# A change to a kernel

A Trainium2 kernel in raw Bass. Each change is traced through the code before it is run; then its result is given, and at the end why.

## The inputs

The reference program's inputs, by name, type and shape:

~~~text
x: float32 [8, 128, 256]
ctx_2048: float32 [8, 128, 256]
mask_Bx1x2048_bf1: bool [8, 1, 256]
mask_BxS2_ik0: int32 [8, 128]
mask_BxS2_bf1: bool [8, 128]
L0_xattn_Wq: float32 [128, 128]
L0_xattn_bq: float32 [128]
L0_xattn_Wk: float32 [128, 128]
L0_xattn_bk: float32 [128]
L0_xattn_Wv: float32 [128, 128]
L0_xattn_bv: float32 [128]
L1_xattn_q_w: float32 [256, 256]
L1_xattn_q_b: float32 [256]
L1_xattn_kv_w: float32 [256, 512]
L1_xattn_kv_b: float32 [512]
L1_xattn_out_w: float32 [256, 256]
L1_xattn_out_b: float32 [256]
L1_xattn_postnorm_w: float32 [256]
L1_xattn_mlp_w1: float32 [256, 1024]
L1_xattn_mlp_b1: float32 [1024]
L1_xattn_mlp_w2: float32 [1024, 256]
L1_xattn_mlp_b2: float32 [256]
L2_xattn_ln1_scale: float32 [256]
L2_xattn_ln1_offset: float32 [256]
L2_xattn_wq1: float32 [256, 2048]
L2_xattn_bq1: float32 [2048]
L2_xattn_wk1: float32 [256, 2048]
L2_xattn_bk1: float32 [2048]
L2_xattn_wv1: float32 [256, 2048]
L2_xattn_bv1: float32 [2048]
L2_xattn_wo1: float32 [2048, 256]
L2_xattn_bo1: float32 [256]
L2_xattn_bias_k1: float32 [1, 1, 16, 128]
L2_xattn_bias_v1: float32 [1, 1, 16, 128]
L2_xattn_ln2_scale: float32 [256]
L2_xattn_ln2_offset: float32 [256]
L2_xattn_wq2: float32 [256, 2048]
L2_xattn_bq2: float32 [2048]
L2_xattn_wk2: float32 [256, 2048]
L2_xattn_bk2: float32 [2048]
L2_xattn_wv2: float32 [256, 2048]
L2_xattn_bv2: float32 [2048]
L2_xattn_wo2: float32 [2048, 256]
L2_xattn_bo2: float32 [256]
L2_xattn_bias_k2: float32 [1, 1, 16, 128]
L2_xattn_bias_v2: float32 [1, 1, 16, 128]
L2_xattn_ln_mlp_scale: float32 [256]
L2_xattn_ln_mlp_offset: float32 [256]
L2_xattn_w_fc1: float32 [256, 1024]
L2_xattn_b_fc1: float32 [1024]
L2_xattn_w_fc2: float32 [1024, 256]
L2_xattn_b_fc2: float32 [256]
L3_xattn_ln1_w: float32 [256]
L3_xattn_ln1_b: float32 [256]
L3_xattn_q_w: float32 [256, 256]
L3_xattn_q_b: float32 [256]
L3_xattn_k_w: float32 [256, 256]
L3_xattn_k_b: float32 [256]
L3_xattn_v_w: float32 [256, 256]
L3_xattn_v_b: float32 [256]
L3_xattn_cproj_w: float32 [256, 256]
L3_xattn_cproj_b: float32 [256]
L3_xattn_ln2_w: float32 [256]
L3_xattn_ln2_b: float32 [256]
L3_xattn_fc_w: float32 [256, 1024]
L3_xattn_fc_b: float32 [1024]
L3_xattn_proj_w: float32 [1024, 256]
L3_xattn_proj_b: float32 [256]
~~~

## The kernel

This version passes the check below. Parts that the changes do not touch are left out, as marked.

~~~python
from contextlib import ExitStack
import numpy as np
import concourse.bass as bass
from concourse import mybir
F32 = mybir.dt.float32
F32R = mybir.dt.float32r
U8 = mybir.dt.uint8
I32 = mybir.dt.int32
ACT = mybir.ActivationFunctionType
ALU = mybir.AluOpType
AX = mybir.AxisListType
P = 128
B = 8
D = 256
KT = D // P
H = 16
DK2 = 128
PAIRS = H // 2
FF = 4 * D
FT = FF // P
GT = FT + 2
PACK = 1024
MASKED = -float(2 ** 100)
Q0_SCALE = 8 ** -0.5
Q2_SCALE = DK2 ** -0.5
PACKS = ["L0w0"]
for _n in (["L0sel", "L1att", "L1sel", "L1w1_", "L1w2_", "L3sel"] + [f"L2p{i}_" for i in range(2 * PAIRS)]
           + ["L2w1_", "L2w2_", "L3att", "L3w1_", "L3w2_"]):
    PACKS += [_n + "0", _n + "1"]
STORED_AT = {n: i for i, n in enumerate(PACKS)}
PACKS = [n for n in PACKS if not n.startswith(("L3sel", "L0w"))]
PACK_AT = {n: i for i, n in enumerate(PACKS)}
PARTS = 4
HI_AT = {}
# ... lines 35 to 37 left out
COLS = {}
# ... lines 39 to 43 left out
NCOLS = sum(w for _, w in COLS.values())
ROWS = ["L0v", "L1v", "L1o", "L1b2", "L2bo1", "L2bo2", "L2b2", "L3v", "L3o", "L3b2"]
ROW_SET = 5
ATT = {
    "L1": dict(iters=4, keys=256, units=2, key_tiles=2, stack_a=2, stack_d=1),
    "L3": dict(iters=4, keys=128, units=1, key_tiles=1, stack_a=2, stack_d=1),
}
STEPS = 4
AFFINE = {"L1r": ("L1w", None), "L2n1": ("L2lw1", "L2lb1"), "L2n2": ("L2lw2", "L2lb2"), "L2nm": ("L2mw", "L2mb"),
          "L3n1": ("L3lw", "L3lb"), "L3nm": ("L3mw", "L3mb")}
T_LAG = 3
PROBS = 4
WO_LATE = 5 - T_LAG
TE_ACT = {"L1": 2, "L3": 2}
L0_STEPS = 4 * B
L0_UNITS = 4 * L0_STEPS
L0_LAG = 9
L0_STACKS = 4
L0_BLOCKS = 5
L0_PTS = 12
L1_START = 140
COVER = {("R", 54): 7, ("R", 125): 10, ("R", 126): 4, ("R", 127): 11}
SEAM_COVER = {("nT", "L2nm", 0): 5, ("nT", "L2nm", 2): 6, ("pq", "L3", 0): 6, ("S", "L3", 2): 9}
LATE = {"L1": ("dq", "dk", "w", "nT"),
        "L3": ("dq", "dk", "pq", "pk", "OUT", "WO", "dv", "w", "nT")}
GROUPS = {"L1r": ((0, 1, 2), (3,)), "L2n1": ((0, 1, 2), (3,)), "L2n2": ((0, 1), (2, 3)), "L2nm": ((0, 1), (2, 3)),
          "L3n1": ((0, 1, 2), (3,)), "L3nm": ((0, 1), (2, 3))}
NORMS = ["ctx", "lat", "L1r", "L2n1", "L2n2", "L2nm", "L3n1", "L3nm"]
def first_order():
    at = {}
    def put(tick, *e, st="L0"):
        at.setdefault(tick, []).append((st, *e))
# ... lines 76 to 133 left out
def att_order(ph):
    c = ATT[ph]
    U = c["units"]
    per_step = 2 * U
    per_it = STEPS * per_step
    total = c["iters"] * per_it
# ... lines 140 to 142 left out
    after = {"L1": "L1r", "L3": "L3nm"}[ph]
    more = {}
    def put(u, *e):
        more.setdefault(u, []).append(e)
# ... lines 147 to 169 left out
        for _, e, k in dense:
            yield (e, 0, k)
    for _, e, k in prep:
        yield (e, 0, k)
    if ph == "L3":
        yield ("nT", "L3n1", 1)
    for u in range(total + T_LAG + 4):
        s, r = divmod(u, per_step)
        if u < total:
            yield ("S", u)
        w = u - T_LAG - 2
        if ph == "L3" and 0 <= u - T_LAG < total:
            yield ("T", u - T_LAG)
        if w >= 0 and w < total and w % U == U - 1:
            yield ("PV", w // U)
            if w % per_it == per_it - 1:
                yield ("OUT", w // per_it)
        if ph == "L1" and 0 <= u - T_LAG < total:
            yield ("T", u - T_LAG)
        for it in range(c["iters"]):
            if w == (it + 1) * per_it + ((WO_LATE if ph == "L3" else 1) if it + 1 < c["iters"] else 0):
                yield ("WO", it)
        if u < total:
            for at, e, k in prep:
                if r == at and s + 1 < c["iters"] * STEPS:
                    yield (e, s + 1, k)
            for at, e, k in dense:
                it, o = divmod(u - at, per_it)
                if o == 0 and it >= 0 and it + 1 < c["iters"]:
                    yield (e, it + 1, k)
        yield from more.get(u, [])
def dense_at(ph, it, e, k):
    order = {"L1": [("dk", 0), ("dq", 0), ("dk", 1)], "L3": [("dk", 0), ("dq", 0)]}[ph]
    return len(order) * it + order.index((e, k)) + 1
BANKED = ("dq", "dk", "dv", "pq", "pk", "pp", "P2", "N", "OUT", "WO", "nT")
# ... lines 205 to 219 left out
def first_keys(p):
    return [("k", p, hd, ch) for hd in range(2) for ch in range(2)]
def unit(g):
    p, r = divmod(g, 8)
    return (r % 2, r // 2) if p % PAIRS == PAIRS - 1 else divmod(r, 4)
def scored(hh):
    p, hd = divmod(hh, 2)
    return 8 * p + (7 + hd if p % PAIRS == PAIRS - 1 else 4 * hd + 4)
def gathered(p, b2):
    return 8 * p + (2 * b2 + 2 if p % PAIRS == PAIRS - 1 else 4 + b2 + 1)
# ... lines 230 to 232 left out
        last = p % PAIRS == PAIRS - 1
# ... lines 234 to 310 left out
        after = {"L1": "L2n1", "L2": "L3n1"}[name]
        yield ("nS", after, 0)
        yield ("nX", after, 0)
    keys = first_keys(0)
# ... lines 315 to 341 left out
QK_AT = {}
for _n, _e in enumerate(e for e in [*mlp_order("L1"), *wide_order()] if e[0] in ("q", "k")):
    QK_AT[_e] = _n + 1
def build(nc, x, ctx_in, mask_t, mask_s2, mask_s3, packs, cols, rows, l2rows, inds, ident_in, out):
    stack = ExitStack()
    with stack:
        def sb(name, shape, dt=F32):
            return stack.enter_context(nc.sbuf_tensor(name, shape, dt))
        def sem(name):
            return stack.enter_context(nc.semaphore(name))
        ps = stack.enter_context(nc.psum_tensor("ps", [P, 8, 512], F32))
        S_BANK, T_BANK, O_BANK, J_BANK = 0, 2, 4, 6
        SCORE_BANKS = {"L1": (0, 1), "L3": (0, 1)}
        OUT_BANKS = {"L1": (4, 5), "L3": (4, 5)}
        L0_S, L0_X, L0_O = (0, 1, 5), (2, 3), 4
        X = sb("X", [P, B, D])
        XH = sb("XH", [P, B, D])
        wraw = sb("wraw", [P, 2, PACK])
        ident = sb("ident", [P, P])
# ... lines 361 to 363 left out
        prob, probT = pt[:, 8:12, :], pt[:, 5:8, :]
        nmax = sb("nmax", [P, 4, 4])
        psums = sb("psums", [P, 4, 4])
        prec = sb("prec", [P, 4, 4])
# ... lines 368 to 371 left out
        nm = sb("nm", [P, 3, 2, 4])
# ... lines 373 to 382 left out
        fs = sb("fs", [P, 10264])
        rs = sb("rs", [P, 15360], F32R)
        def carve(t, at, shape):
            n = int(np.prod(shape))
            names = "abcdef"[:len(shape)]
            kw = {c: k for c, k in zip(names[1:], shape[1:])}
            v = t[:, at:at + n]
            if len(shape) > 1:
                v = v.rearrange(f"p ({' '.join(names)}) -> p {' '.join(names)}", **kw)
            return v, at + n
        def carve2(t, at, shape):
            h, at = carve(t, at, shape)
            l, at = carve(t, at, shape)
            return [h, l], at
# ... lines 397 to 399 left out
        awA, _ = carve2(rs, A1, [4, KT, D])
# ... lines 401 to 409 left out
        kb2, _ = carve(rs, A3, [2, 4, D])
        kbd = [kb2[:, i, :, :] for i in range(2)] + [kb3[:, i, :, :] for i in range(3)]
        aw = {"L1": awA, "L3": awA}
        qs, o = carve(rs, A2, [2, 512])
        dq, o = carve2(rs, o, [2, D])
        dk, o = carve2(rs, o, [2, 512])
        uu, o = carve2(rs, o, [2, 2, P])
        assert o <= 13312
        mk = ht[1][:, :, :, :].rearrange("p f b n -> p (f b n)")
        vt, o = carve(fs, 0, [2, 2, 2, H, 32])
        va, o2 = carve(fs, 0, [2, 2, H, 32])
        nat, o2 = carve(fs, o2, [2, 2, 2, P])
        pv, o2 = carve(fs, o2, [2, 2 * D])
        assert o2 <= o
        ms, o = carve(fs, o, [2, B, D])
        xqk, o = carve(fs, o, [2, D])
        w0, o = carve(fs, o, [3, P])
        msq, o = carve(fs, o, [D])
        assert o <= 10264
        pw = [carve2(rs, A1, [4, 512])[0], carve2(rs, A0, [4, 512])[0]]
        cc, o = carve2(rs, A2, [2, B, P])
        assert o <= 13312
        qT, o = carve(fs, 0, [3, B, P])
        kT, o = carve(fs, o, [3, B, P + 1])
        v2, o = carve(fs, o, [2, B, 2, P])
        assert o <= 10264
        def first_layer(k0, k1):
            return [[t[:, i * FF:(i + 1) * FF] for t in (k0, k1)] for i in range(2)]
        def span(at):
            return carve(rs, at, [2 * FF])[0]
# ... lines 440 to 444 left out
        gfA, _ = carve(fs, 8704, [2, 512])
        gfB, _ = carve(fs, 6168, [2, 512])
# ... lines 447 to 462 left out
        vzero = sem("values_zeroed")
# ... lines 464 to 468 left out
        dch = sem("vector_chain")
        out_done = sem("output_written")
        A = {ph: {n: sem(f"{ph}_{n}") for n in ["hi", "dense", "stA", "stD", "vals", "sm", "mx", "ex", "rc", "nm", "tm", "teA", "teD",
                                                "pm", "oeA", "mask", "oeD", "done"]} for ph in ATT}
        Z = {n: sem(f"L0_{n}") for n in ("mask", "xq", "dense", "st", "sm", "mx", "nl", "s2", "zero", "xm", "ex", "vd", "vals", "pm",
# ... lines 474 to 476 left out
        L = {n: sem(f"L2_{n}") for n in ("qk", "v", "sm", "mx", "ex", "rc", "nm", "tm", "teA", "teD", "pm", "ch", "cl", "acc")}
        M = {m: {n: sem(f"{m}_{n}") for n in ("gelu", "lo", "dn", "out")} for m in ("L1m", "L2m", "L3m")}
        N = {n: {k: sem(f"{n}_{k}") for k in (["hi", "lo"] if n in ("ctx", "lat") else ["stat", "sq", "xh", "a", "lo"])}
             for n in NORMS}
        block = stack.enter_context(nc.Block())
        def C(name, i=0):
            return col[:, COLS[name][0] + i:COLS[name][0] + i + 1]
        def R(name):
            return row[:, ROWS.index(name) % ROW_SET, :]
        def copied(eng, ph, i):
            n = TE_ACT[ph]
            if i % n == 0:
                eng.wait_ge(A[ph]["teA"], i // n + 1)
            else:
                eng.wait_ge(A[ph]["teD"], i - i // n)
        def dense_keys(ph, part, it, m):
            return dk[part][:, m // 2, :] if ph == "L1" else dk[part][:, m // 2, (it % 2) * D:(it % 2 + 1) * D]
        def rows_moved(eng, ph, s):
            before = 0 if ph == "L1" else 6 * 2 * STEPS + 2 * 4
            eng.wait_ge(ks_in[s % 2], 16 * (before + 6 * (s // 2 + 1) + 2 * (s // STEPS + 1)))
        def key_block(s, j):
            r = slice(32 * j, 32 * j + 32)
            return kbd[s % L0_BLOCKS][r, j, :].bitcast(F32), qk[r, s % L0_STACKS, D:2 * D].bitcast(F32)
        def taken(eng, name):
            n = PACK_AT[name]
            eng.wait_ge(w_lo[n % 2], n // 2 + 1)
        def loaded(eng, name):
            n = PACK_AT[name]
            eng.wait_ge(l_in[n % 2], 16 * (n // 2 + 1))
        def scaled(k):
            return XH[:, 2 * k:2 * k + 2, :].rearrange("p q d -> p (q d)")
        def pack_dst(name, part, parts):
            half = int(name[-1])
            base = name[:-1]
# ... lines 511 to 523 left out
            def both_inputs(b0, b1, s):
                sp.dma_start(X[:, b0:b1, :], x[b0:b1].rearrange("b p d -> p b d")).then_inc(s, 16)
                sp.dma_start(XH[:, b0:b1, :], ctx_in[b0:b1].rearrange("b p d -> p b d")).then_inc(s, 16)
            def more_inputs(g):
                both_inputs(max(2 * g, 1), 2 * g + 2, x_in[g])
            def key_blocks(s):
                sp.wait_ge(Z["st"], s + 1)
                if s < L0_BLOCKS:
                    sp.wait_ge(Z["zero"], s + 1)
                else:
                    sp.wait_ge(Z["xm"], 4 * (s - L0_BLOCKS) + 4)
                for j in range(2 if s == 0 else 4):
                    sp.dma_start(*key_block(s, j)).then_inc(kb_in[s % 2], 16)
# ... lines 537 to 559 left out
            def pack(n):
                if n >= 2:
                    sp.wait_ge(w_lo[n % 2], n // 2)
                sp.dma_start(wraw[:, n % 2, :], packs[STORED_AT[PACKS[n]]]).then_inc(l_in[n % 2], 16)
# ... lines 564 to 618 left out
        def _(pe):
            filled = [0]
            freed_by = [[], []]
            def j_bank():
                i = filled[0] % 2
                for s, v in freed_by[i]:
                    pe.wait_ge(s, v)
                return ps[:, J_BANK + i, :]
            def j_full(last, *frees):
                last.then_inc(jm, 1)
                freed_by[filled[0] % 2] = frees
                filled[0] += 1
            def three(dst, w, m, start, stop):
                nc.tensor.matmul(dst, w[0], m[1], start=start, stop=False)
                nc.tensor.matmul(dst, w[1], m[0], start=False, stop=False)
                return nc.tensor.matmul(dst, w[0], m[0], start=False, stop=stop)
            def both(f):
                return [f(0), f(1)]
            def fill(bank, n):
                for _ in range(n):
                    nc.tensor.matmul(bank[:, 0:P], ident[:, :], ident[:, :], start=True, stop=True)
            def cover(*at):
                if at in SEAM_COVER:
                    fill(ps[:, T_BANK, :], SEAM_COVER[at])
# ... lines 643 to 661 left out
            def dense(ph, e, it, k, a):
# ... lines 663 to 668 left out
                W = lambda kind, f, t: both(lambda i: aw[ph][i][:, kind, f, t * P:(t + 1) * P])
# ... lines 670 to 718 left out
            def att(ph, e, i, *k):
                c, a = ATT[ph], A[ph]
                U, KTL = c["units"], c["key_tiles"]
# ... lines 722 to 730 left out
                elif e == "S":
# ... lines 732 to 737 left out
                    if i >= n:
                        pe.wait_ge(a["ex"], i - n + 1)
                    elif ph == "L1":
                        pe.wait_ge(Z["mx"], L0_UNITS)
                    bank = ps[:, SCORE_BANKS[ph][i % n], :]
                    if ph == "L1":
                        if r == 1:
                            rows_moved(pe, ph, s)
                        last = nc.tensor.matmul(bank, qs[:, s % 2, k * D + im * P:k * D + (im + 1) * P],
                                                ks[ph][s % 2][:, (2 * k + im) * 512:(2 * k + im + 1) * 512], start=True, stop=True)
                    else:
                        for g in range(2):
                            if r == 0 and g == 1:
                                rows_moved(pe, ph, s)
                            last = nc.tensor.matmul(bank[:, g * D:(g + 1) * D], qs[:, s % 2, g * D + im * P:g * D + (im + 1) * P],
                                                    ks[ph][s % 2][:, (2 * g + im) * D:(2 * g + im + 1) * D], start=True, stop=True)
                    last.then_inc(a["sm"], 1)
                elif e == "T":
                    pe.wait_ge(a["nm"], i + 1)
                    if i >= 2:
                        copied(pe, ph, i - 2)
                    elif ph == "L1":
                        pe.wait_ge(Z["ex"], L0_UNITS)
                    for k in range(4):
                        last = nc.tensor.transpose(ps[:, T_BANK + i % 2, k * P:(k + 1) * P], prob[:, i % PROBS, k * P:(k + 1) * P],
                                                   ident[:, :])
                    last.then_inc(a["tm"], 1)
                elif e == "PV":
                    it, r = divmod(i, 2 * STEPS)
                    m, im = divmod(r, 2)
                    u1 = (i + 1) * U - 1
                    for u in range(u1 - U + 1, u1 + 1):
                        copied(pe, ph, u)
                    if m == 0:
                        pe.wait_ge(a["vals"], 2 * it + im + 1 if ph == "L1" else it + 1)
                        n = len(OUT_BANKS[ph])
                        if it >= n and im == 0:
                            pe.wait_ge(a["oeD"], it - n + 1)
                        elif ph == "L1" and im == 0:
                            pe.wait_ge(Z["pv"], L0_STEPS // 2)
                    bank = ps[:, OUT_BANKS[ph][it % len(OUT_BANKS[ph])], im * D:(im + 1) * D]
                    begin = m == 0 and im == 0
                    for t in range(KTL):
                        for q in range(4):
                            slot = (i * U + q // nh) % 3
                            c0 = ((q % nh) * KTL + t) * P
                            last = nc.tensor.matmul(bank[32 * q:32 * q + 32, (m // 2) * P:(m // 2 + 1) * P],
                                                    vt[:, it % 2, im, t, 4 * m + q, :], probT[:, slot, c0:c0 + P],
                                                    start=begin and t == 0, stop=m % 2 == 1 and t == KTL - 1,
                                                    skip_group_check=True)
                    last.then_inc(a["pm"], 1)
                elif e == "WO":
                    pe.wait_ge(a["oeD"], i + 1)
                    bank = j_bank()
                    for im in range(2):
# ... lines 793 to 909 left out
            def warm(n):
                for _ in range(n):
                    nc.tensor.matmul(ps[:, L0_O, 0:D], w0[:, 0, :], X[:, 0, :], start=True, stop=True)
# ... lines 913 to 1022 left out
        def _(act):
            taken = [0]
            def j_take():
                j = taken[0]
                taken[0] += 1
                act.wait_ge(jm, j + 1)
                return ps[:, J_BANK + j % 2, :]
            def j_skip():
                taken[0] += 1
            def take(name, part=0, parts=PARTS):
                if name not in HI_AT:
                    return
                loaded(act, name)
                n = PACK_AT[name]
                at = part * (PACK // PARTS)
                nc.scalar.copy(pack_dst(name, part, parts)[0], wraw[:, n % 2, at:at + parts * (PACK // PARTS)])\
                  .then_inc(w_hi[n % 2], parts)
            def norm_step(e, name, k):
                n = N[name]
                affine = AFFINE.get(name)
                if e == "nS":
                    act.wait_ge(n["stat"], k + 1)
                    g = slice(2 * GROUPS[name][k][0], 2 * GROUPS[name][k][-1] + 2)
                    nc.scalar.activation(sd[:, 1, g], sd[:, 0, g], ACT.Sqrt,
                                         bias=eps[:, 1:2] if name == "L1r" else eps[:, 0:1]).then_inc(n["sq"], 1)
                if e != "nT":
                    return
# ... lines 1050 to 1061 left out
            def att(ph, e, i, *k):
# ... lines 1063 to 1073 left out
                elif e == "dk" and ph == "L1":
                    nc.scalar.activation(dk[0][:, k[0], :], j_take(), ACT.Identity, bias=C("L1k", k[0])).then_inc(a["hi"], 1)
                elif e in ("dq", "dk"):
                    bank = j_take()
# ... lines 1078 to 1081 left out
                elif e == "pq":
                    if i >= 2:
                        act.wait_ge(a["sm"], 2 * U * (i - 1))
                    bank = j_take()
                    nc.scalar.activation(qs[:, i % 2, :], bank, ACT.Identity, bias=C("ones1")).then_inc(a["stA"], 1)
                elif e == "pk":
                    if i >= 2:
# ... lines 1089 to 1091 left out
                    bank = j_take()
                    n = 2 * c["keys"]
                    src = bank[0:64, 0:n].rearrange("p (m n) -> p m n", m=2)
                    dst = ks[ph][i % 2][0:64, 0:2 * n].rearrange("p (m h n) -> p m h n", m=2, h=2)
                    nc.scalar.copy(dst[:, :, 0, :], src).then_inc(a["stA"], 1)
                elif e == "S":
                    act.wait_ge(a["mx"], i + 1)
                    if i >= PROBS:
                        act.wait_ge(a["tm"], i - PROBS + 1)
                    elif ph == "L1":
                        act.wait_ge(Z["pm"], L0_STEPS // 2 - 1)
                    for h in range(nh):
                        last = nc.scalar.activation(prob[:, i % PROBS, h * keys:(h + 1) * keys],
                                                    ps[:, SCORE_BANKS[ph][i % len(SCORE_BANKS[ph])], h * keys:(h + 1) * keys], ACT.Exp,
                                                    bias=nmax[:, i % 4, h:h + 1], accum_out=psums[:, i % 4, h:h + 1])
                    last.then_inc(a["ex"], 1)
                elif e == "T":
                    if i % TE_ACT[ph] == 0:
                        act.wait_ge(a["tm"], i + 1)
                        if i >= 3:
                            act.wait_ge(a["pm"], (i - 3) // U + 1)
                        elif ph == "L1":
                            act.wait_ge(Z["pm"], L0_STEPS // 2)
                        nc.scalar.copy(probT[:, i % 3, :], ps[:, T_BANK + i % 2, :]).then_inc(a["teA"], 1)
                elif e == "OUT":
                    act.wait_ge(a["pm"], 2 * STEPS * (i + 1))
                    bank = ps[:, OUT_BANKS[ph][i % len(OUT_BANKS[ph])], :]
                    if i > 0:
                        act.wait_ge(a["done"], i)
                    nc.scalar.copy(uu[0].rearrange("p m t n -> p (m t n)"), bank).then_inc(a["oeA"], 1)
            def wide(order):
                for e in order:
                    if e[0] in ("nS", "nX", "nT"):
                        norm_step(*e)
                    elif e[0] in ("q", "k"):
                        kind, p, hd, ch = e
                        layer, hh = p // PAIRS, 2 * p + hd
                        h = hh % H
                        bank = j_take()
# ... lines 1131 to 1150 left out
                    elif e[0] == "S":
                        g = e[1]
                        act.wait_ge(L["mx"], g + 1)
                        if g >= PROBS:
                            act.wait_ge(L["tm"], g - PROBS + 1)
                        for k in range(2):
                            last = nc.scalar.activation(prob[:, g % PROBS, k * D:k * D + P + 1], ps[:, S_BANK + g % 2, k * D:k * D + P + 1],
                                                        ACT.Exp, bias=nmax[:, g % 4, k:k + 1], accum_out=psums[:, g % 4, k:k + 1])
                        last.then_inc(L["ex"], 1)
                    elif e[0] == "T":
                        g = e[1]
                        if g % 2 == 0:
                            act.wait_ge(L["tm"], g + 1)
                            if g >= 3:
                                act.wait_ge(L["pm"], g - 2)
                            nc.scalar.copy(probT[:, g % 3, 0:D], ps[:, T_BANK, 0:D]).then_inc(L["teA"], 1)
                    elif e[0] == "PV":
                        g = e[1]
                        p = g // 8
                        hd, b2 = unit(g)
                        act.wait_ge(L["pm"], g + 1)
                        if p >= 1:
                            act.wait_ge(L["acc"], 4 * (p - 1) + b2 + 1)
# ... lines 1174 to 1261 left out
        def _(dve):
            taken = [0]
            links = [0]
            def link(ins):
                links[0] += 1
                ins.then_inc(dch, 1)
                dve.wait_ge(dch, links[0])
            def j_take():
                j = taken[0]
                taken[0] += 1
                dve.wait_ge(jm, j + 1)
                return ps[:, J_BANK + j % 2, :]
            def j_skip():
                taken[0] += 1
            def f32(ap):
                return ap.bitcast(F32)
# ... lines 1278 to 1292 left out
            def stats(src, k, s, v, name):
                dve.wait_ge(s, v)
                for b in (2 * k, 2 * k + 1):
                    last = nc.vector.bn_stats(st6[:, b, :], src[:, b, :])
                if k in (GROUPS[name][0][-1], B // 2 - 1):
                    link(last)
# ... lines 1299 to 1359 left out
            def att(ph, e, i, *k):
# ... lines 1361 to 1363 left out
                total = c["iters"] * STEPS * 2 * U
                def reciprocal(u):
                    dve.wait_ge(a["ex"], u + 1)
                    if u >= 4:
                        dve.wait_ge(a["nm"], u - 3)
                    nc.vector.reciprocal(prec[:, u % 4, 0:nh], psums[:, u % 4, 0:nh]).then_inc(a["rc"], 1)
                if e == "w":
                    take(i, *k)
# ... lines 1372 to 1375 left out
                elif e == "dk" and ph == "L1":
                    bank = j_take()
                    dve.wait_ge(a["hi"], dense_at(ph, i, e, k[0]))
                    nc.vector.scalar_tensor_tensor(dk[1][:, k[0], :], bank, C("L1k", k[0]), f32(dk[0][:, k[0], :]),
                                                   ALU.add, ALU.subtract).then_inc(a["dense"], 1)
                elif e in ("dq", "dk"):
                    bank = j_take()
                    dve.wait_ge(a["hi"], dense_at(ph, i, e, k[0]))
                    for t in range(2):
                        hi, lo = [dq[p][:, t, :] if e == "dq" else dense_keys(ph, p, i, 2 * t) for p in range(2)]
                        last = nc.vector.scalar_tensor_tensor(lo, bank[:, t * D:(t + 1) * D], C(ph + e[1], t),
                                                              f32(hi), ALU.add, ALU.subtract)
                    last.then_inc(a["dense"], 1)
                elif e == "dv":
                    if i == 0:
                        dve.wait_ge(vzero, {"L1": 2, "L3": 3}[ph])
                    bank = j_take()
                    for s in range(2):
                        im, t = (k[0], s) if ph == "L1" else (s, 0)
                        src = bank[:, s * D:(s + 1) * D].rearrange("p (t e q d) -> p e t q d", t=2, e=2, q=4)
                        bias = R(ph + "v").rearrange("p (t e q d) -> p e t q d", t=2, e=2, q=4)
                        dst = vt[:, i % 2, im, t, :, :].rearrange("p (t e q) c -> p e t q c", t=2, e=2)
                        for half in range(2):
                            last = nc.vector.tensor_tensor(dst[:, half, :, :, 16 * half:16 * half + 16], src[:, half], bias[:, half],
                                                           ALU.add)
                    last.then_inc(a["vals"], 1)
                elif e == "pq":
                    j_skip()
                elif e == "pk":
                    if i >= 2:
                        dve.wait_ge(a["sm"], 2 * U * (i - 1))
                    else:
                        dve.wait_ge(g_setup, 2 + i if ph == "L1" else 4 + i)
                    bank = j_take()
                    n = 2 * c["keys"]
                    src = bank[64:128, 0:n].rearrange("p (m n) -> p m n", m=2)
                    dst = ks[ph][i % 2][64:128, 0:2 * n].rearrange("p (m h n) -> p m h n", m=2, h=2)
                    nc.vector.tensor_copy(dst[:, :, 1, :], src).then_inc(a["stD"], 1)
                elif e == "S":
                    dve.wait_ge(a["sm"], i + 1)
                    nc.vector.tensor_reduce(nmax[:, i % 4, 0:nh], ps[:, SCORE_BANKS[ph][i % len(SCORE_BANKS[ph])], :].rearrange("p (h n) -> p h n", h=nh),
                                            AX.X, ALU.max, negate=True).then_inc(a["mx"], 1)
                    if i >= 1:
                        reciprocal(i - 1)
                    if i == total - 1:
                        reciprocal(i)
                elif e == "T":
                    if i % TE_ACT[ph]:
                        dve.wait_ge(a["tm"], i + 1)
                        if i >= 3:
                            dve.wait_ge(a["pm"], (i - 3) // U + 1)
                        elif ph == "L1":
                            dve.wait_ge(Z["pm"], L0_STEPS // 2)
                        nc.vector.tensor_copy(probT[:, i % 3, :], ps[:, T_BANK + i % 2, :]).then_inc(a["teD"], 1)
                elif e == "OUT":
                    dve.wait_ge(a["oeA"], i + 1)
                    nc.vector.tensor_tensor(uu[1].rearrange("p m t n -> p (m t n)"), ps[:, OUT_BANKS[ph][i % len(OUT_BANKS[ph])], :],
                                            f32(uu[0].rearrange("p m t n -> p (m t n)")), ALU.subtract).then_inc(a["oeD"], 1)
                elif e == "WO":
                    bank = j_take()
                    dve.wait_ge(ybias, 4 * (0 if ph == "L1" else 5) + i + 1)
                    dst = (XH if ph == "L1" else X)[:, 2 * i:2 * i + 2, :]
                    nc.vector.tensor_tensor(dst, bank.rearrange("p (b n) -> p b n", b=2), dst, ALU.add).then_inc(a["done"], 1)
                    stats(XH if ph == "L1" else X, i, a["done"], i + 1, {"L1": "L1r", "L3": "L3nm"}[ph])
            def wide(order):
                for e in order:
                    if e[0] in ("nS", "nX", "nT"):
                        norm_step(*e)
                    elif e[0] in ("q", "k"):
# ... lines 1445 to 1452 left out
                    elif e[0] == "v":
# ... lines 1454 to 1458 left out
                        nc.vector.tensor_tensor(v2[:, p % 2, 2 * k:2 * k + 2, :, :].rearrange("p b h n -> p b (h n)"), bank,
                                                bvr[:, p % 2, 0:1, :].broadcast_to([P, 2, D]), ALU.add).then_inc(L["v"], 1)
                    elif e[0] == "WO":
                        _, p, b2 = e
# ... lines 1463 to 1467 left out
                        dst = X[:, 2 * b2:2 * b2 + 2, :]
                        nc.vector.tensor_tensor(dst, bank, dst, ALU.add).then_inc(L["acc"], 1)
                        if p % PAIRS == PAIRS - 1:
                            stats(X, b2, L["acc"], 4 * p + b2 + 1, "L2n2" if p < PAIRS else "L2nm")
                    elif e[0] == "S":
                        g = e[1]
                        dve.wait_ge(L["sm"], g + 1)
                        nc.vector.tensor_reduce(nmax[:, g % 4, 0:2],
                                                ps[:, S_BANK + g % 2, :].rearrange("p (h n) -> p h n", h=2)[:, :, 0:P + 1],
                                                AX.X, ALU.max, negate=True).then_inc(L["mx"], 1)
                    elif e[0] == "R":
                        g = e[1]
                        dve.wait_ge(L["ex"], g + 1)
                        if g >= 4:
                            dve.wait_ge(L["nm"], g - 3)
                        nc.vector.reciprocal(prec[:, g % 4, 0:2], psums[:, g % 4, 0:2]).then_inc(L["rc"], 1)
                    elif e[0] == "T":
                        g = e[1]
                        if g % 2 == 1:
                            dve.wait_ge(L["tm"], g + 1)
                            if g >= 3:
                                dve.wait_ge(L["pm"], g - 2)
                            nc.vector.tensor_copy(probT[:, g % 3, 0:D], ps[:, T_BANK + 1, 0:D]).then_inc(L["teD"], 1)
                    elif e[0] == "PV":
# ... lines 1492 to 1533 left out
            def key_mask(c):
                nc.vector.tensor_scalar(mk[0:1, c], mt8[0:1, :, :].rearrange("p a b -> p (a b)")[:, c], 0.0, MASKED, ALU.is_equal, ALU.mult)\
                  .then_inc(Z["mask"], 1)
            key_mask(slice(0, D))
            take("L0sel0")
            def second_mask():
                nc.vector.tensor_copy(indr[0:1, :], pt[0:1, 2, P:2 * P])
                nc.vector.tensor_scalar(mb13[0:1, :], pt[0:1, 3:6, :].bitcast(I32).rearrange("p a b -> p (a b)")[:, 0:B * P],
                                        0.0, MASKED, ALU.is_equal, ALU.mult).then_inc(A["L1"]["mask"], 1)
            def l0(e, i, *k):
# ... lines 1544 to 1596 left out
                elif e == "S":
# ... lines 1598 to 1601 left out
                    nc.vector.tensor_reduce(nm[:, s % 3, im, 2 * p:2 * p + 2],
                                            ps[:, L0_S[i % len(L0_S)], :].rearrange("p (h n) -> p h n", h=2),
                                            AX.X, ALU.max, negate=True).then_inc(Z["mx"], 1)
                elif e == "P2":
                    bank = j_take()
                    if i >= 2:
                        dve.wait_ge(Z["xm"], 4 * (i - 2) + 4)
                    nc.vector.tensor_tensor(qs2[:, i % 2, :], bank[:, 0:D], f32(qk[:, i % L0_STACKS, 0:D]), ALU.add).then_inc(Z["s2"], 1)
                elif e == "N":
                    b = i // 2
                    bank = j_take().rearrange("p (g c) -> p g c", c=32)
                    if i >= 4 and i % 2 == 0:
                        dve.wait_ge(Z["oeA"], b - 1)
                    rc = rcp[:, i % 2, :]
                    link(nc.vector.reciprocal(rc, bank[:, :, 16]))
# ... lines 1617 to 1623 left out
            for st, *e in late(first_order(), LATE["L1"], "L1"):
                l0(*e) if st == "L0" else att(st, *e)
            nc.vector.tensor_scalar(mb13[0:1, :], mraw3[:, :], 0.0, MASKED, ALU.is_equal, ALU.mult).then_inc(A["L3"]["mask"], 1)
            for e in mlp_order("L1"):
                mlp("L1", e)
# ... lines 1629 to 1637 left out
        def _(pool):
            glinks = [0]
            def link(ins):
                glinks[0] += 1
                ins.then_inc(g_link, 1)
                pool.wait_ge(g_link, glinks[0])
            def normalise(a, u, nh, keys, stride):
                pool.wait_ge(a["rc"], u + 1)
                pr = prob[:, u % PROBS, :].rearrange("p (h n) -> p h n", n=stride)[:, 0:nh, 0:keys]
                nc.gpsimd.tensor_tensor(pr, pr, prec[:, u % 4, 0:nh].unsqueeze(2).broadcast_to([P, nh, keys]), ALU.mult)\
                  .then_inc(a["nm"], 1)
            def zero_keys(ph):
                nc.gpsimd.memset(ks[ph][0].bitcast(F32), 0.0)
                nc.gpsimd.memset(ks[ph][1].bitcast(F32), 0.0).then_inc(g_setup, 1)
            def zero_values():
                nc.gpsimd.memset(fs[:, 0:4096], 0.0).then_inc(vzero, 1)
            def att(ph, e, i, *k):
                c, a = ATT[ph], A[ph]
                U, keys = c["units"], c["keys"]
                if e == "S":
                    normalise(a, i, 4 // U, keys, keys)
                    if ph == "L1" and i in (4, 14):
                        pool.wait_ge(Z["vd"], B)
                        pool.wait_ge(fin, 4 if i == 4 else 8)
                    if ph == "L1" and (4 <= i < 8 or 14 <= i < 18):
                        add_row(XH, "L1o", i - 4 if i < 8 else i - 10)
                    if ph == "L1" and 20 <= i < 20 + B:
                        add_row(X, "L1b2", i - 20)
                    if ph == "L3" and 1 <= i <= B:
                        add_row(X, "L3o", i - 1)
            def add_row(dst, name, b):
                ins = nc.gpsimd.tensor_tensor(dst[:, b, :], X[:, b, :], R(name), ALU.add)
                if b % 2:
                    ins.then_inc(ybias, 1)
            link(nc.gpsimd.memset(NM.rearrange("p a b c -> p (a b c)").bitcast(F32), 0.0))
            link(nc.gpsimd.memset(indk.bitcast(F32), 0.0))
            link(nc.gpsimd.memset(mk.bitcast(F32), 0.0))
            for c in (25, 26):
                link(nc.gpsimd.memset(indk[32:33, :].rearrange("p (g c) -> p g c", c=32)[:, :, c].bitcast(F32), 1.0))
            nc.gpsimd.memset(mk[32:33, :].bitcast(F32), 1.0).then_inc(g_setup, 1)
            pool.wait_ge(g_setup, 1)
            for i in range(2):
                nc.gpsimd.memset(kbd[i].rearrange("p j n -> p (j n)").bitcast(F32), 0.0).then_inc(Z["zero"], 1)
            pool.wait_ge(w_lo[0], 1)
            link(nc.gpsimd.memset(va.rearrange("p a t h c -> p (a t h c)"), 0.0))
            nc.gpsimd.memset(va.rearrange("p a t h c -> p (a t h) c")[:, :, 16], 1.0).then_inc(vzero, 1)
            for i in range(2, L0_BLOCKS):
                nc.gpsimd.memset(kbd[i].rearrange("p j n -> p (j n)").bitcast(F32), 0.0).then_inc(Z["zero"], 1)
            def l0(e, i, *k):
                if e == "dl" and i > 0:
                    pool.wait_ge(Z["xq"], i + 1)
                    if i >= 2:
                        pool.wait_ge(Z["st"], 4 * (i - 1))
                    src = xqk.rearrange("p a n -> p (a n)")
                    hi, lo = dqk[:, i % 2, 0, :], dqk[:, i % 2, 1, :]
                    link(nc.gpsimd.tensor_copy(hi, src))
                    nc.gpsimd.tensor_tensor(lo, src, hi.bitcast(F32), ALU.subtract).then_inc(Z["dense"], 1)
                elif e == "vq":
                    pool.wait_ge(Z["vd"], i + 1)
                    for t in range(2):
                        v = va[:, i % 2, t, :, 0:8]
                        last = nc.gpsimd.tensor_tensor(va[:, i % 2, t, :, 8:16], v, v, ALU.mult)
                    last.then_inc(Z["vals"], 1)
                elif e == "NL":
                    pool.wait_ge(Z["mx"], 4 * i + 4)
                    if i >= 3:
                        pool.wait_ge(Z["s2"], i - 2)
                    src = nm[:, i % 3, :, :]
                    cols = NM[:, i % 3, :, :].rearrange("p m (g c) -> p m g c", c=32)
                    link(nc.gpsimd.tensor_copy(cols[:, :, :, 25], src))
                    nc.gpsimd.tensor_tensor(cols[:, :, :, 26], src, cols[:, :, :, 25].bitcast(F32), ALU.subtract).then_inc(Z["nl"], 1)
                elif e == "xn":
                    pool.wait_ge(Z["dense"], i + 1)
                    if i == 0:
                        pool.wait_ge(l0n, 1)
                    nc.gpsimd.tensor_scalar(X[:, i, :], X[:, i, :], mv[:, i, 0:1], sd[:, 3, i:i + 1], ALU.subtract, ALU.mult)\
                      .then_inc(xn_done, 1)
                elif e == "vr":
                    pool.wait_ge(Z["oeA"], i + 1)
                    if i > 0:
                        pool.wait_ge(l0var, i)
                    link(nc.gpsimd.tensor_tensor(msq, ms[:, 0, i, :], ms[:, 0, i, :], ALU.mult))
                    link(nc.gpsimd.tensor_tensor(ms[:, 1, i, :], ms[:, 1, i, :], msq, ALU.subtract))
                    nc.gpsimd.tensor_scalar(ms[:, 1, i, :], ms[:, 1, i, :], 0.0, None, ALU.max).then_inc(l0var, 1)
                elif e == "mul":
                    two = slice(2 * i, 2 * i + 2)
                    pool.wait_ge(l0dev, i // 2 + 1)
                    pool.wait_ge(xn_done, 2 * i + 2)
                    nc.gpsimd.tensor_tensor(X[:, two, :], X[:, two, :], ms[:, 1, two, :], ALU.mult).then_inc(l0mul, 1)
                elif e == "zk":
                    if i == 0:
                        pool.wait_ge(Z["sm"], L0_UNITS)
                        pool.wait_ge(Z["s2"], L0_STEPS)
                    else:
                        pool.wait_ge(Z["xm"], L0_UNITS)
                    nc.gpsimd.memset(ks["L1"][i].bitcast(F32), 0.0).then_inc(g_setup, 1)
                elif e == "zv":
                    pool.wait_ge(Z["oeA"], B)
                    zero_values()
            for st, *e in first_order():
                l0(*e) if st == "L0" else att(st, *e)
            for layer in range(2):
                pool.wait_ge(N[f"L2n{layer + 1}"]["xh"], B)
                if layer == 1:
                    pool.wait_ge(rowb_in, 16)
                for u in range(8 * PAIRS):
                    if layer == 0 and u == 2 * B:
                        nc.gpsimd.memset(ks["L3"][0].bitcast(F32), 0.0).then_inc(g_setup, 1)
                    normalise(L, 8 * PAIRS * layer + u, 2, P, D)
                    if u < B:
                        add_row(X, f"L2bo{layer + 1}", u)
            pool.wait_ge(N["L2nm"]["xh"], B)
            for b in range(B):
                if b % 2 == 0:
                    pool.wait_ge(M["L2m"]["gelu"], 2 * b + 1)
                add_row(X, "L2b2", b)
                part = nc.gpsimd.memset(fs[:, 512 * b:512 * (b + 1)], 0.0)
            part.then_inc(vzero, 1)
            pool.wait_ge(M["L2m"]["out"], B // 2)
            nc.gpsimd.memset(ks["L3"][1].bitcast(F32), 0.0).then_inc(g_setup, 1)
            pool.wait_ge(N["L3n1"]["xh"], B)
            for e in att_order("L3"):
                att("L3", *e)
            for b in range(B):
                if b % 2 == 0:
                    pool.wait_ge(N["L3nm"]["xh"], b + 2)
                    pool.wait_ge(M["L3m"]["gelu"], max(2 * b + 1, 3))
                add_row(X, "L3b2", b)
def selection(ph):
    S = np.zeros((4, 4, P, P), np.float32)
# ... lines 1768 to 1779 left out
def kernel(**inputs):
# ... lines 1781 to 1783 left out
    def tiles(w):
        return w.reshape(-1, P, w.shape[1]).transpose(1, 0, 2)
    def flat(*ws):
        return np.concatenate([w.reshape(P, -1) for w in ws], 1)
    packs = [np.concatenate([flat(*(g[f"L0_xattn_W{k}"].T for k in "qkv")), np.zeros((P, PACK - 3 * P), np.float32)], 1)]
    def add(w):
        assert w.shape == (P, 2 * PACK), w.shape
        packs.extend([w[:, :PACK], w[:, PACK:]])
    def out_rows(w):
        return w.reshape(2, 2, 4, 16, D).transpose(0, 2, 1, 3, 4).reshape(D, D)
# ... lines 1794 to 1840 left out
    for name, a in arrays.items():
        a = np.ascontiguousarray(a)
        sent[f"in_{name}"] = a
        args.append(nc.dram_tensor(f"in_{name}", a.shape, mybir.dt.from_np(a.dtype), kind="ExternalInput").ap())
    args.append(nc.dram_tensor("out_0", (B, P, D), F32, kind="ExternalOutput").ap())
# ... lines 1846 to 1849 left out
~~~

## The check

Each version is built for the chip and then run in the instruction-level simulator with its race detector on. The run must end, and the outputs must be finite and agree with the reference within bounds. A version can fail by a data race, a semaphore race, a deadlock, NaN or inf, wrong values, a read of memory that it has not written, or a refusal by the build. The simulator fills memory that was never written with NaN and refuses most reads of bytes that still belong to an earlier tile.

## Change 1, to the kernel above

~~~diff
--- before.py
+++ after.py
@@ -14,6 +14,7 @@
 D = 256
 KT = D // P
 H = 16
+HD = D // H
 DK2 = 128
 PAIRS = H // 2
 FF = 4 * D
@@ -53,7 +54,6 @@
           "L3n1": ("L3lw", "L3lb"), "L3nm": ("L3mw", "L3mb")}
 T_LAG = 3
 PROBS = 4
-WO_LATE = 5 - T_LAG
 TE_ACT = {"L1": 2, "L3": 2}
 L0_STEPS = 4 * B
 L0_UNITS = 4 * L0_STEPS
@@ -182,12 +182,17 @@
             yield ("T", u - T_LAG)
         if w >= 0 and w < total and w % U == U - 1:
             yield ("PV", w // U)
-            if w % per_it == per_it - 1:
+            if ph == "L1" and w % per_it == per_it - 1:
                 yield ("OUT", w // per_it)
+        if ph == "L3" and 2 <= w <= total and w % 2 == 0:
+            yield ("NO", w // 2 - 1)
+        for it in range(c["iters"] if ph == "L3" else 0):
+            if w == (it + 1) * per_it + (2 if it + 1 < c["iters"] else 0):
+                yield ("OUT", it)
         if ph == "L1" and 0 <= u - T_LAG < total:
             yield ("T", u - T_LAG)
         for it in range(c["iters"]):
-            if w == (it + 1) * per_it + ((WO_LATE if ph == "L3" else 1) if it + 1 < c["iters"] else 0):
+            if w == (it + 1) * per_it + (4 if ph == "L3" and it + 1 < c["iters"] else 1 if ph == "L3" or it + 1 < c["iters"] else 0):
                 yield ("WO", it)
         if u < total:
             for at, e, k in prep:
@@ -421,6 +426,7 @@
         nat, o2 = carve(fs, o2, [2, 2, 2, P])
         pv, o2 = carve(fs, o2, [2, 2 * D])
         assert o2 <= o
+        attn, _ = carve(fs, o, [2, 2, D])
         ms, o = carve(fs, o, [2, B, D])
         xqk, o = carve(fs, o, [2, D])
         w0, o = carve(fs, o, [3, P])
@@ -489,6 +495,8 @@
                 eng.wait_ge(A[ph]["teA"], i // n + 1)
             else:
                 eng.wait_ge(A[ph]["teD"], i - i // n)
+        def sums(s):
+            return ps[:, O_BANK + s % 2, 0:2 * P].rearrange("p (m q c) -> p m q c", m=2, q=4)
         def dense_keys(ph, part, it, m):
             return dk[part][:, m // 2, :] if ph == "L1" else dk[part][:, m // 2, (it % 2) * D:(it % 2 + 1) * D]
         def rows_moved(eng, ph, s):
@@ -753,7 +761,7 @@
                                                     ks[ph][s % 2][:, (2 * g + im) * D:(2 * g + im + 1) * D], start=True, stop=True)
                     last.then_inc(a["sm"], 1)
                 elif e == "T":
-                    pe.wait_ge(a["nm"], i + 1)
+                    pe.wait_ge(a["nm" if ph == "L1" else "ex"], i + 1)
                     if i >= 2:
                         copied(pe, ph, i - 2)
                     elif ph == "L1":
@@ -762,6 +770,26 @@
                         last = nc.tensor.transpose(ps[:, T_BANK + i % 2, k * P:(k + 1) * P], prob[:, i % PROBS, k * P:(k + 1) * P],
                                                    ident[:, :])
                     last.then_inc(a["tm"], 1)
+                elif e == "PV" and ph == "L3":
+                    it, r = divmod(i, 2 * STEPS)
+                    m, im = divmod(r, 2)
+                    copied(pe, ph, i)
+                    if r == 0:
+                        pe.wait_ge(a["vals"], it + 1)
+                    if i >= 4 and im == 0:
+                        pe.wait_ge(a["nm"], i // 2 - 1)
+                    for q in range(4):
+                        last = nc.tensor.matmul(sums(i // 2)[:, im, q, 0:HD + 1], probT[:, i % 3, q * P:(q + 1) * P],
+                                                vt[:, it % 2, im, 0, 4 * m + q, 0:HD + 1], start=True, stop=True)
+                    last.then_inc(a["pm"], 1)
+                elif e == "OUT" and ph == "L3":
+                    pe.wait_ge(a["nm"], STEPS * (i + 1))
+                    bank = j_bank()
+                    for im in range(2):
+                        for t in range(2):
+                            last = nc.tensor.transpose(bank[:, (2 * im + t) * P:(2 * im + t + 1) * P], attn[:, i % 2, im, t * P:(t + 1) * P],
+                                                       ident[:, :])
+                    j_full(last, (a["oeA"], i + 1), (a["oeD"], i + 1))
                 elif e == "PV":
                     it, r = divmod(i, 2 * STEPS)
                     m, im = divmod(r, 2)
@@ -1101,9 +1129,12 @@
                     elif ph == "L1":
                         act.wait_ge(Z["pm"], L0_STEPS // 2 - 1)
                     for h in range(nh):
-                        last = nc.scalar.activation(prob[:, i % PROBS, h * keys:(h + 1) * keys],
-                                                    ps[:, SCORE_BANKS[ph][i % len(SCORE_BANKS[ph])], h * keys:(h + 1) * keys], ACT.Exp,
-                                                    bias=nmax[:, i % 4, h:h + 1], accum_out=psums[:, i % 4, h:h + 1])
+                        p_h = prob[:, i % PROBS, h * keys:(h + 1) * keys]
+                        s_h = ps[:, SCORE_BANKS[ph][i % len(SCORE_BANKS[ph])], h * keys:(h + 1) * keys]
+                        if ph == "L1":
+                            last = nc.scalar.activation(p_h, s_h, ACT.Exp, bias=nmax[:, i % 4, h:h + 1], accum_out=psums[:, i % 4, h:h + 1])
+                        else:
+                            last = nc.scalar.activation(p_h, s_h, ACT.Exp, bias=nmax[:, i % 4, h:h + 1])
                     last.then_inc(a["ex"], 1)
                 elif e == "T":
                     if i % TE_ACT[ph] == 0:
@@ -1114,8 +1145,11 @@
                             act.wait_ge(Z["pm"], L0_STEPS // 2)
                         nc.scalar.copy(probT[:, i % 3, :], ps[:, T_BANK + i % 2, :]).then_inc(a["teA"], 1)
                 elif e == "OUT":
-                    act.wait_ge(a["pm"], 2 * STEPS * (i + 1))
-                    bank = ps[:, OUT_BANKS[ph][i % len(OUT_BANKS[ph])], :]
+                    if ph == "L1":
+                        act.wait_ge(a["pm"], 2 * STEPS * (i + 1))
+                        bank = ps[:, OUT_BANKS[ph][i % len(OUT_BANKS[ph])], :]
+                    else:
+                        bank = j_take()
                     if i > 0:
                         act.wait_ge(a["done"], i)
                     nc.scalar.copy(uu[0].rearrange("p m t n -> p (m t n)"), bank).then_inc(a["oeA"], 1)
@@ -1391,7 +1425,12 @@
                         dve.wait_ge(vzero, {"L1": 2, "L3": 3}[ph])
                     bank = j_take()
                     for s in range(2):
-                        im, t = (k[0], s) if ph == "L1" else (s, 0)
+                        if ph == "L3":
+                            last = nc.vector.tensor_tensor(vt[:, i % 2, s, 0, :, 0:HD],
+                                                           bank[:, s * D:(s + 1) * D].rearrange("p (h d) -> p h d", d=HD),
+                                                           R("L3v").rearrange("p (h d) -> p h d", d=HD), ALU.add)
+                            continue
+                        im, t = k[0], s
                         src = bank[:, s * D:(s + 1) * D].rearrange("p (t e q d) -> p e t q d", t=2, e=2, q=4)
                         bias = R(ph + "v").rearrange("p (t e q d) -> p e t q d", t=2, e=2, q=4)
                         dst = vt[:, i % 2, im, t, :, :].rearrange("p (t e q) c -> p e t q c", t=2, e=2)
@@ -1415,10 +1454,20 @@
                     dve.wait_ge(a["sm"], i + 1)
                     nc.vector.tensor_reduce(nmax[:, i % 4, 0:nh], ps[:, SCORE_BANKS[ph][i % len(SCORE_BANKS[ph])], :].rearrange("p (h n) -> p h n", h=nh),
                                             AX.X, ALU.max, negate=True).then_inc(a["mx"], 1)
-                    if i >= 1:
+                    if ph == "L1" and i >= 1:
                         reciprocal(i - 1)
-                    if i == total - 1:
+                    if ph == "L1" and i == total - 1:
                         reciprocal(i)
+                elif e == "NO":
+                    it, m = divmod(i, STEPS)
+                    dve.wait_ge(a["pm"], 2 * i + 2)
+                    if m == 0 and it >= 2:
+                        dve.wait_ge(a["oeA"], it - 1)
+                    rc = prec[:, 2 * (i % 2):2 * (i % 2) + 2, 0:4]
+                    link(nc.vector.reciprocal(rc, sums(i)[:, :, :, HD]))
+                    dst = attn[:, it % 2, :, m // 2 * P:(m // 2 + 1) * P].rearrange("p m (q e d) -> p e m q d", q=4, e=2)[:, m % 2, :, :, :]
+                    nc.vector.tensor_tensor(dst, sums(i)[:, :, :, 0:HD], rc.unsqueeze(3).broadcast_to([P, 2, 4, HD]),
+                                            ALU.mult).then_inc(a["nm"], 1)
                 elif e == "T":
                     if i % TE_ACT[ph]:
                         dve.wait_ge(a["tm"], i + 1)
@@ -1428,8 +1477,9 @@
                             dve.wait_ge(Z["pm"], L0_STEPS // 2)
                         nc.vector.tensor_copy(probT[:, i % 3, :], ps[:, T_BANK + i % 2, :]).then_inc(a["teD"], 1)
                 elif e == "OUT":
+                    bank = ps[:, OUT_BANKS[ph][i % len(OUT_BANKS[ph])], :] if ph == "L1" else j_take()
                     dve.wait_ge(a["oeA"], i + 1)
-                    nc.vector.tensor_tensor(uu[1].rearrange("p m t n -> p (m t n)"), ps[:, OUT_BANKS[ph][i % len(OUT_BANKS[ph])], :],
+                    nc.vector.tensor_tensor(uu[1].rearrange("p m t n -> p (m t n)"), bank,
                                             f32(uu[0].rearrange("p m t n -> p (m t n)")), ALU.subtract).then_inc(a["oeD"], 1)
                 elif e == "WO":
                     bank = j_take()
@@ -1655,7 +1705,8 @@
                 c, a = ATT[ph], A[ph]
                 U, keys = c["units"], c["keys"]
                 if e == "S":
-                    normalise(a, i, 4 // U, keys, keys)
+                    if ph == "L1":
+                        normalise(a, i, 4 // U, keys, keys)
                     if ph == "L1" and i in (4, 14):
                         pool.wait_ge(Z["vd"], B)
                         pool.wait_ge(fin, 4 if i == 4 else 8)
@@ -1664,6 +1715,7 @@
                     if ph == "L1" and 20 <= i < 20 + B:
                         add_row(X, "L1b2", i - 20)
                     if ph == "L3" and 1 <= i <= B:
+                        pool.wait_ge(a["ex"], i)
                         add_row(X, "L3o", i - 1)
             def add_row(dst, name, b):
                 ins = nc.gpsimd.tensor_tensor(dst[:, b, :], X[:, b, :], R(name), ALU.add)
@@ -1751,8 +1803,10 @@
                 if b % 2 == 0:
                     pool.wait_ge(M["L2m"]["gelu"], 2 * b + 1)
                 add_row(X, "L2b2", b)
-                part = nc.gpsimd.memset(fs[:, 512 * b:512 * (b + 1)], 0.0)
-            part.then_inc(vzero, 1)
+                if b < 2:
+                    ones = nc.gpsimd.memset(vt[:, b, :, 0, :, HD], 1.0)
+                if b == 1:
+                    ones.then_inc(vzero, 1)
             pool.wait_ge(M["L2m"]["out"], B // 2)
             nc.gpsimd.memset(ks["L3"][1].bitcast(F32), 0.0).then_inc(g_setup, 1)
             pool.wait_ge(N["L3n1"]["xh"], B)
~~~

### Trace

1. Hunks, in order.
- `HD = D // H` = 16. `WO_LATE` goes.
- `att_order`: L3 gains `NO`; L3 `OUT` and `WO` move to later `w`.
- `attn` is carved at `fs[4096:5120]`.
- `sums(s)`: bank 4 + s%2, columns 0:256 as [2,4,32].
- PE: L3 `T` waits `ex`; new L3 `PV` and `OUT` (transposes into a J bank).
- ACT: L3 exp without `accum_out`; L3 `OUT` takes a J bank.
- DVE: `dv` writes `vt[..., 0:16]`; `reciprocal` is L1 only; `NO` uses `prec`, `attn`, `nm`; `OUT` takes a J bank.
- Pool: L3 `normalise` is dropped; `add_row` waits `ex`; the zero memset of `fs[0:4096]` becomes ones in column 16, `vzero`.

2. Schedule. L3 has U = 1, per_it = 8, total = 32, w = u - 5, and u runs to 38, so w reaches 33. `NO` i = w//2-1 gives i = 0 at w=2 and 15 at w=32. `OUT` falls at w = 10, 18, 26, 32. `WO` falls at 12, 20, 28 and 33, the last at u=38, inside `range(total + T_LAG + 4)` = range(39). Nothing in these three lists is lost.

3. Are the PV operands right? PV index 8·it+2m+im gives `sums(i//2)` = step 4·it+m, slice [im, q, 0:17]. The weights are `probT[:, i % 3, q*P...]`; the old slot with nh = 4 was the same i%3 and q·128. The moving operand is `vt[:, it%2, im, 0, 4m+q, 0:17]`, fp32 SBUF, 17 columns at offsets 32 apart, one bank. Each matmul is `start=True, stop=True`. The Trainium skill (PSUM page) says `first_mm` clears bits over the bank, not data, so eight such results in one bank do not harm each other.

4. Who writes all 17 columns of `vt`? `dv` writes `[:, i%2, s, 0, :, 0:HD]`, head h straight from the projection. Old `dst` used head (t e q) in the same order, only with column offset 16·half, so head numbering holds. Column 16 comes from Pool, `vt[:, b, :, 0, :, HD]` for b = 0, 1, covering both slots and both im. Columns 17 to 31 and t=1 are not read in L3. The increment sits on b=1's memset, giving `vzero` = 3 after 1 (va) and 2 (`zero_values`). DVE `dv` at i=0 waits 3, then increments `vals`, on which PE waits. Each Q7 core is FIFO on its own partitions, so completion of the second memset on all cores covers the first.

5. Do the ones land on live data? `vt` slot 1 starts at fs 2048, where L2 had `qT` (0:3072) and `kT` (3072:6168). Formerly those bytes were zeroed after later `gelu` counts; now they are written after `gelu` >= 1. L2's reads precede `pool.wait_ge(N["L2nm"]["xh"], B)`, because X for that norm depends on every L2 unit. The printed MLP carves in fs are gfA 8704+ and gfB 6168 to 7192, clear of 4096. Lines 447 to 462 are left out; no printed line puts MLP data below 4096.

6. `attn` at 4096:5120 overlaps `ms` (L0) and `kT` (L2), both finished before L3. It lies below gfB. No printed L3 buffer shares it.

7. `NO` arithmetic. `pm` >= 2i+2 covers PV 2i and 2i+1. `rc` = `prec[:, 2*(i%2):+2, 0:4]` is [P,2,4], equal to `sums(i)[:, :, :, 16]`. `link` makes DVE wait before `rc` is read, as the Vector page demands for same-engine read-after-write. The multiply has one PSUM and one SBUF input, which is legal. `dst` splits 128 columns as (q e d) and takes e = m%2: shape [P,2,4,16], matching the source. For m=3: t=1, e=1, head 12+q, in agreement with the old partition 32q+16e+d. Transposing into block 2·im+t reproduces the old (m t n) layout for `uu`.

8. Can PE write bank 4 or 5 under a DVE read? PV i=4 (step 2, bank 4) waits `nm` >= 1, so NO(0) is done; i=30 (step 15, bank 5) waits `nm` >= 14, so NO(13) is done. im=1 follows in the same step, before its NO. For i<4 there is no wait: bank 5 is now touched at i=2 rather than i=8. PE first waits `vals` >= 1, which DVE raises only after its L2 work, so earlier readers are past.

9. Reuse of `attn`: NO at m=0, it=2 waits `oeA` >= 1; ACT's copy followed `jm` from PE's OUT(0) transposes. it=3 waits 2. PE OUT(it) waits `nm` >= 4(it+1), and the last needs 16, with NO(15) yielded before OUT at the same u=37. No cycle there.

10. Removed waits. T now needs only `ex` >= i+1, as nothing else writes `prob`. Reuse of `prob` is held by `tm` >= i-3. `nmax` slot i%4: DVE S(i) follows `sm` i+1, and PE S(i) waited for `ex` with n presumably the two score banks, which covers exp i-4. `psums` has no L3 reader left. With normalise gone, Pool no longer paces itself, but X was fully read at `L3n1 xh` >= 8; `ex` is extra pacing and depends on nothing Pool does in L3. `ybias` counts still rise once per odd b.

11. J-bank order. PE, ACT and DVE each take one for L3 `OUT`; PE frees it on `oeA` and `oeD`. DVE reads after `oeA`, so ACT and DVE do not meet in the bank. L3's J users `dq`, `dk`, `dv`, `pq`, `pk`, `OUT`, `WO` and `nT` are already in `LATE["L3"]`, so their relative order would survive a uniform delay; `late` itself is left out. OUT at u=15, 23, 31 takes the old WO slots ((it+1)·8+7), whose fill pressure existed before. WO moves to 17, 25, 33.

12. Does DVE wait on itself through later WO? OUT to WO is now 2 units apart (3 before), and 1 at the end as before. The `more` entries for L3nm group 0 need WO(1), now u=25 instead of 23. If a DVE norm step stood at u=24 it would come before WO(1). The `put` lines 147 to 169 are left out, so this remains unproved in either direction; no printed line makes the cycle.

13. `uu` reuse: ACT OUT(i) waits `done` >= i; OUT(3) at w=32 follows WO(2) at w=28. PE WO waits `oeD`. Both close.

14. Weighing: layouts, ones column, bank guards and counts agree. The riskiest new access is PE's write to bank 4 + s%2 against DVE's read, closed by `pe.wait_ge(a["nm"], i // 2 - 1)`. The residual doubt is a deadlock from the later WO in unseen order lines. The forecast is a pass.

Verdict before the run: it passes the check (chance of passing: 75 in 100).

### Result

The version passed the check.

## Why change 1 passed

A near version failed with a data race:

~~~text
PsumBankConflict: PSUM bank conflict (core 0): PE WRITE(ps) and the earlier DVE READ(ps) both use PSUM bank 4, partitions 0-31, and nothing orders them: the earlier instruction is DVE instruction #1550 and engine PE is only synchronized with DVE instructions through #1547.
Prior Instruction I-17565 : DVE TensorTensor wait:S[vector_chain]>=135 out=[dt.float32@fs_set+4096:[[10264, 128], [32, 4], [1, 16]]] in=[dt.float32@ps_set+2048:[[4096, 128], [32, 4], [1, 16]], dt.float32@prec_set:[[16, 128], [1, 4], [0, 16]]] op=AluOpType.mult  update:S[L3_nm]++1
[cut]
~~~

From that version to this one (the hunks that bear on the fault; one other is left out):

~~~diff
--- before.py
+++ after.py
@@ -496,7 +496,6 @@
             else:
                 eng.wait_ge(A[ph]["teD"], i - i // n)
-        def sums(i):
-            at = i // 2 % 4 * P
-            return ps[:, O_BANK + i % 2, at:at + P].rearrange("p (q c) -> p q c", q=4)
+        def sums(s):
+            return ps[:, O_BANK + s % 2, 0:2 * P].rearrange("p (m q c) -> p m q c", m=2, q=4)
         def dense_keys(ph, part, it, m):
             return dk[part][:, m // 2, :] if ph == "L1" else dk[part][:, m // 2, (it % 2) * D:(it % 2 + 1) * D]
@@ -778,12 +777,12 @@
                     if r == 0:
                         pe.wait_ge(a["vals"], it + 1)
-                    if i >= 8:
-                        pe.wait_ge(a["nm"], i - 7)
+                    if i >= 4 and im == 0:
+                        pe.wait_ge(a["nm"], i // 2 - 1)
                     for q in range(4):
-                        last = nc.tensor.matmul(sums(i)[:, q, 0:HD + 1], probT[:, i % 3, q * P:(q + 1) * P],
+                        last = nc.tensor.matmul(sums(i // 2)[:, im, q, 0:HD + 1], probT[:, i % 3, q * P:(q + 1) * P],
                                                 vt[:, it % 2, im, 0, 4 * m + q, 0:HD + 1], start=True, stop=True)
                     last.then_inc(a["pm"], 1)
                 elif e == "OUT" and ph == "L3":
-                    pe.wait_ge(a["nm"], 2 * STEPS * (i + 1))
+                    pe.wait_ge(a["nm"], STEPS * (i + 1))
                     bank = j_bank()
                     for im in range(2):
@@ -1461,12 +1460,12 @@
                         reciprocal(i)
                 elif e == "NO":
-                    it, r = divmod(i, 2 * STEPS)
-                    m, im = divmod(r, 2)
-                    dve.wait_ge(a["pm"], i + 1)
-                    if r == 0 and it >= 2:
+                    it, m = divmod(i, STEPS)
+                    dve.wait_ge(a["pm"], 2 * i + 2)
+                    if m == 0 and it >= 2:
                         dve.wait_ge(a["oeA"], it - 1)
-                    link(nc.vector.reciprocal(prec[:, i % 4, 0:4], sums(i)[:, :, HD]))
-                    dst = attn[:, it % 2, im, (m // 2) * P:(m // 2 + 1) * P].rearrange("p (q e d) -> p e q d", q=4, e=2)[:, m % 2, :, :]
-                    nc.vector.tensor_tensor(dst, sums(i)[:, :, 0:HD], prec[:, i % 4, 0:4].unsqueeze(2).broadcast_to([P, 4, HD]),
+                    rc = prec[:, 2 * (i % 2):2 * (i % 2) + 2, 0:4]
+                    link(nc.vector.reciprocal(rc, sums(i)[:, :, :, HD]))
+                    dst = attn[:, it % 2, :, m // 2 * P:(m // 2 + 1) * P].rearrange("p m (q e d) -> p e m q d", q=4, e=2)[:, m % 2, :, :, :]
+                    nc.vector.tensor_tensor(dst, sums(i)[:, :, :, 0:HD], rc.unsqueeze(3).broadcast_to([P, 2, 4, HD]),
                                             ALU.mult).then_inc(a["nm"], 1)
                 elif e == "T":
~~~

The change could most easily have broken at the output banks 4 and 5, where PE fills sums while DVE still reads earlier ones. The deciding rule, on the skill's PSUM page and in the message, is that a bank and 32-partition quadrant is the unit; disjoint columns of it still collide.

In the near version `sums(i)` put unit i in bank `O_BANK + i % 2`, column block `i // 2 % 4`. Units 0, 2, 4 and 6 thus shared bank 4, yet PE waited only `if i >= 8`, for `nm` at `i - 7`. That guards a column block's reuse, not the bank. The message's read `ps_set+2048` is bank 4, column 0; with `fs_set+4096` and `prec_set` offset 0 it fits unit 0 or 16. The PE write is likely unit 2 or 18; the message does not name it.

In the passing version a bank holds one whole step. DVE reads it only after `dve.wait_ge(a["pm"], 2 * i + 2)`, so both PV units have landed. PE refills it only after `pe.wait_ge(a["nm"], i // 2 - 1)`, which for step s means NO(s-2), the bank's last reader, is done. At i=4 that is `nm` >= 1; at i=30 it is 14. On a chip: not run.

The trace in hindsight. The forecast was right. Step 8 decided it: it paired PE's write with the DVE read by bank and recounted `nm` >= 1 at i=4 and 14 at i=30 correctly. Step 10's "presumably the two score banks" was a guess, and its claim that X was fully read at `xh` >= 8 leans on left-out norm lines. Step 8's case i<4 and step 5's MLP buffers also lean on left-out lines. Step 12 left open a cycle from the later WO in left-out order lines; the result settles that no such deadlock occurs in the simulator. Step 11's doubt about `late` is settled in the same way.

To carry over. When several small matmul results are packed into one PSUM bank and drained by another engine, check that the writer's wait covers the last read of the whole bank and quadrant, not only of the columns it reuses.
